# A change to a kernel

A Trainium2 kernel in raw Bass. Each change is traced through the code before it is run; then its result is given, and at the end why.

## The kernel

This version passes the check below. Parts that the changes do not touch are left out, as marked.

~~~python
from contextlib import ExitStack
import concourse.bass as bass
from concourse import mybir
F32 = mybir.dt.float32
I32 = mybir.dt.int32
U16 = mybir.dt.uint16
BF16 = mybir.dt.bfloat16
F16 = mybir.dt.float16
ALU = mybir.AluOpType
ACT = mybir.ActivationFunctionType
AX = mybir.AxisListType
P = 128
ds = bass.ds
def graph_layer(nc, x, src, dst, W_w, W_b, a_w, a_b, Wq, Wkv, Wproj, bproj, router_w, w1, b1, w2, b2, out):
    N, D = x.shape
    E = src.shape[0]
    X = router_w.shape[0]
    H = 8
    DH = D // H
# ... lines 20 to 25 left out
    assert EFULL == P - 1 and EREST > 0
# ... lines 27 to 37 left out
    for a, z in COLS:
        BATCH.append(BATCH[-1] + (z - a) // NC)
# ... lines 40 to 51 left out
    assert QT * P * CH + P < 32768 and BC // 2 <= P and BC % 2 == 0
    assert TT <= 256 and N <= 7 * 1024 and CW * W <= 512
    U7 = max(u for u in range(1, 8) if W % u == 0)
    TW = D + 2
# ... lines 56 to 62 left out
    with ExitStack() as ctx:
# ... lines 64 to 70 left out
        def part(*shape):
# ... lines 72 to 75 left out
            assert place[0] <= W * TW
# ... lines 77 to 94 left out
        assert free + 6 * NB * P <= 2 * W * P
# ... lines 96 to 99 left out
        x_rows = [big[:, free + n * 2 * (D + 1):free + (n + 1) * 2 * (D + 1)].rearrange("p (j c) -> p j c", j=2)
                  for n in range(2)]
        assert X * D <= 4 * PE_ * D and free + 4 * (D + 1) <= 2 * W * P
# ... lines 103 to 107 left out
        wwx = sb("wwx", [P, 2, TW])
        wkvT = sb("wkvT", [P, 2, 2 * D])
# ... lines 110 to 114 left out
        ident = sb("ident", [P, P])
        onesf = sb("onesf", [P, P])
        before = sb("before", [P, P])
# ... lines 118 to 132 left out
        for k in (TT, P, P, P):
            hots.append([])
            for _ in range(2):
                hots[-1].append(big[:, free:free + k * NC // 2].bitcast(F16).rearrange("p (i r u) -> p i r u", i=NC // 2, u=2))
                free += k * NC // 2
        assert free <= 2 * W * P
# ... lines 139 to 147 left out
        assert T % 2 == 0
# ... lines 149 to 192 left out
        def piece(*shape, dt=F32, of=None):
            n = 1
            for k in shape:
                n *= k
            size = n if dt in (F32, I32) else -(-n // 2)
            a, at[0] = at[0], at[0] + size
            assert at[0] <= SCR
            v = scr[:, a:a + size]
            if dt is not F32:
                v = v.bitcast(dt)[:, 0:n]
            if len(shape) > 1:
                names = [f"d{k}" for k in range(len(shape))]
                v = v.rearrange(f"p ({' '.join(names)}) -> p {' '.join(names)}", **dict(zip(names, shape)))
            return v
        def pairs(a, n, of=None):
            if of is None:
# ... lines 209 to 214 left out
        assert TG * P <= T + T // 2 and TG <= 8 and TT <= 4 * NG
        HC = BC // 2
        srank, si, ai, bi = piece(BC), piece(BC, dt=I32), piece(BC, dt=I32), piece(BC, dt=I32)
        th, ph = piece(BC, dt=F16), piece(BC, dt=F16)
        colt = piece(2, W, dt=F16)[0:HC]
        vi, vhi, vlo = (piece(BC, dt=I32)[0:W] for _ in range(3))
        vh, vl = (piece(BC, dt=F16)[0:W] for _ in range(2))
        lbd, lbc = piece(W)[0:W], piece(1)[0:W]
        chunks = piece(W, dt=I32)
        chunkf, total, delta = piece(W), piece(W), piece(W)
        steps_ = piece(W + 1)
        adst, asrc, wbb, bpb, prod = piece(D), piece(D), piece(TW), piece(D), piece(D)
# ... lines 227 to 229 left out
        xn = [piece(D + 1) for _ in range(XR)]
        TR = 4
# ... lines 232 to 234 left out
        assert TR * TW + XR * D <= 10 * D
# ... lines 236 to 239 left out
        assert NBL * TT <= T
        node = piece(T, dt=I32)
        startw, stw, inw = (tiles[0:64, T + T // 2 + TT + n * NG:T + T // 2 + TT + (n + 1) * NG] for n in range(3))
        assert TT + 3 * NG <= 4 * NG + 2
        at[0] = 0
        Shi = [piece(NC // 2, P, 2, dt=F16) for _ in range(2)]
        Slo = [piece(NC // 2, P, 2, dt=F16) for _ in range(2)]
        U = piece(D + 1)
        extra = at[0]
        x_cols = [piece(2, 2 * P) for _ in range(2)]
        ev, rv = piece(2, 2 * P), piece(2, 2 * P)
# ... lines 251 to 257 stand in the diff
        place[0] = 0
        G = part(GR, GT, TW)
        Gh = work[:, 0:GR * GT * TW].bitcast(F16).rearrange("p (r j c) -> p r j c", r=GR, j=GT)
        def tiled(n=1):
            return part(n * NC * P // 2).bitcast(F16)
        hot = [tiled().rearrange("p (i r u) -> p i r u", i=NC // 2, u=2) for _ in range(2)]
        V = tiled().rearrange("p (i r u) -> p i r u", i=NC // 2, u=2)
        OT = tiled().rearrange("p (j e) -> p j e", j=ST)
        hh = part(D)
        extra = place[0]
        mm_ = part(2, D)
        qd = part(2, 2 * P)
# ... lines 270 to 280 stand in the diff
        mloc = sb("mloc", [P, GS])
        mx = sb("mx", [P, 2, GS + 1])
        cc = sb("cc", [P, GS])
        dR = sb("dR", [P, 2, GS])
        gg = sb("gg", [P, 4, GS])
        s1 = sb("s1", [P, ST])
        s2 = sb("s2", [P, ST])
        s3 = sb("s3", [P, ST])
# ... lines 289 to 299 left out
        bank = [ctx.enter_context(nc.psum_tensor(f"bank{n}", [P, 512], F32)) for n in range(8)]
        loaded = {n: sem("loaded_" + n) for n in ("edges", "neighbours", "x", "raw", "weights", "experts0", "experts1", "b2", "list")}
# ... lines 302 to 307 left out
        (s_hot, s_col, s_colsb, s_base, s_v, s_rank, s_max, s_b, s_a, s_a1, s_a2, s_perm, s_rec, s_dest,
         s_turned, s_list) = (sem("s_" + k) for k in (
             "hot", "col", "colsb", "base", "v", "rank", "max", "b", "a", "a1", "a2", "perm", "rec", "dest",
             "turned", "list"))
# ... lines 312 to 315 left out
        (n_xn, n_xt, n_xnT, n_wh, n_fd, n_hi, n_less, n_lo, n_bias, n_sum, n_mean, n_var, n_ones) = (
            sem("n_" + k) for k in ("xn", "xt", "xnT", "wh", "fd", "hi", "less", "lo", "bias", "sum", "mean", "var",
# ... lines 318 to 326 left out
        (k_ps, k_raw, k_kk, k_sum, g_sb, g_ps, g_T, c_psum, c_mask, c_ksum, c_mps, c_m) = (
            sem(k) for k in ("k_ps", "k_raw", "k_kk", "k_sum", "g_sb", "g_ps", "g_T", "c_psum", "c_mask", "c_ksum",
                             "c_mps", "c_m"))
        a_q, a_raw, a_qT, a_den, a_rec, a_rt, a_rsb, a_ex, a_qd, a_pj, a_x = (
            sem("a_" + k) for k in ("q", "raw", "qT", "den", "rec", "rt", "rsb", "ex", "qd", "pj", "x"))
# ... lines 332 to 343 left out
        assert NG <= 512
        NB0 = 10
        NODE_AT = {NB0 + w * (BATCH[-1] - 1 - NB0) // (W - 1): w for w in range(W)}
        assert len(NODE_AT) == W and max(NODE_AT) < BATCH[-1]
        BASES_AT = 4
        assert BATCH[1] > NB0 > BASES_AT
        VT = bank[0][:, :].bitcast(F16)
        def spread_of(s):
            return bank[2][:, 0:2 * ST].rearrange("p (j c) -> p j c", c=2)
        PW = -(-W // 2)
        of_pair = [min(2, W - 2 * p) for p in range(PW)]
        EARLY, FIRST_EARLY = 6, 3
# ... lines 356 to 362 stand in the diff
            return 7 if p % 2 == 0 else (4 if p < EARLY else 1)
        NBAT = -(-W // NB)
        of_batch = [min(NB, W - NB * b) for b in range(NBAT)]
        F_AT, at_ = [], max(A_AT) + 9
        for b in range(NBAT):
            whole = -(-(NB * b + of_batch[b]) * NG // (W - 1)) if b + 1 < NBAT else NG
# ... lines 369 to 374 stand in the diff
        S_END = max(ADD_AT) + 1
        FIRST = {F_AT[b]: b for b in range(NBAT)}
        def slot(b, e):
            return b * X + e
        def halves(b):
            return [(j, min(2, of_batch[b] - j)) for j in range(0, of_batch[b], 2)]
        HALF0 = [0]
        for b in range(NBAT):
            HALF0.append(HALF0[-1] + X * len(halves(b)))
        def half_index(b, e, h):
            return HALF0[b] + e * len(halves(b)) + h
        Y_BANK = (7, 1)
# ... lines 387 to 392 left out
        def _(sp):
            a = FROM
            for n, (arr, buf) in enumerate(((src, srci), (dst, dsti))):
# ... lines 396 to 410 left out
            sp.dma_start(wwx[:, :, 0:D], W_w.rearrange("(h p) c -> p h c", p=P)).then_inc(loaded["weights"], 16)
# ... lines 412 to 440 left out
            def turned_rows(load, p):
                for j in range(of_pair[p]):
# ... lines 443 to 446 left out
            def node_rows(p):
                for j in range(of_pair[p]):
                    w = 2 * p + j
                    sp.dma_start(x_rows[p % 2][:, j, :], normed_rows[w * P:(w + 1) * P, :]
# ... lines 451 to 463 left out
            sp.dma_start(listed_t[:, 0:full, :, :].rearrange("p g e c -> p g (e c)"),
                         binned[0:full * P * (P // CH), :].rearrange("(g p k) c -> p g (k c)", p=P, k=P // CH)
                         ).then_inc(loaded["list"], 16)
            if T % P:
                sp.dma_start(listed_t[0:T % P, full, :, :].rearrange("p e c -> p (e c)"),
                             binned[full * P * (P // CH):DUMP, :].rearrange("(p k) c -> p (k c)", k=P // CH)
                             ).then_inc(loaded["list"], 16)
# ... lines 471 to 473 left out
            for s in range(-1, NS):
# ... lines 475 to 487 left out
                    if n > 1:
                        sp.wait_ge(w_hi, n - 1)
                        sp.wait_ge(w_lo, n - 1)
                    sp.dma_start(stages[n % 2], wn[e:e + PE_].rearrange("e (h p) f -> p e h f", p=P)
                                 ).then_inc(loaded[f"experts{n % 2}"], 16)
                if s == B2_AT:
                    sp.wait_ge(w_hi, 2 * PIECES)
                    sp.wait_ge(w_lo, 2 * PIECES)
# ... lines 496 to 503 stand in the diff
                    turned_rows(PW + p, p)
            wid = sp.alloc_register("wid_out")
            for b in range(NBAT):
                sp.wait_ge(m_add, half_index(b, X - 1, len(halves(b)) - 1) + 1)
                for j in range(of_batch[b]):
                    r = b * NB + j
                    if r < W - 1:
                        sp.reg_load(wid, wids[0:1, r:r + 1])
# ... lines 512 to 515 left out
            for i in range(2):
                sp.wait_ge(m_out[i], 16 * sum(of_batch[i::2]))
        @block.gpsimd
        def _(pool):
# ... lines 520 to 532 left out
            pool.memset(ident[:, :], 0.0).then_inc(masks, 1)
# ... lines 534 to 541 left out
            pool.affine_select(out=ident[:, :], in_=ident[:, :], compare_op=ALU.not_equal, fill=1.0, base=0,
# ... lines 543 to 550 left out
            for b, (a, z) in enumerate(COLS):
                n = (z - a) // 2
                pool.wait_ge(s_v, b + 1)
                if b:
                    pool.wait_ge(s_max, -(-(COLS[b - 1][1] - COLS[b - 1][0]) // CW) + sum(
                        -(-(zz - aa) // CW) for aa, zz in COLS[:b - 1]))
                for k, of in enumerate((vh, vl)):
                    pool.dma_start(vrow[k:k + 1, 0:2 * n * W].rearrange("a (w c) -> a w c", w=W),
                                   of[:, 0:2 * n]).then_inc(s_row[b % 2], 16)
# ... lines 560 to 580 left out
        def _(act):
            for n, o in enumerate((wqT[:, :, 0:P], wqT[:, :, P:D], wkvT[:, :, 0:P], wkvT[:, :, P:2 * P],
                                   wkvT[:, :, 2 * P:3 * P], wkvT[:, :, 3 * P:4 * P], wpT[:, :, 0:P],
                                   wpT[:, :, P:D])):
                act.wait_ge(wt_ps, n + 1)
                act.copy(o, bank[n][:, 0:D].rearrange("p (h c) -> p h c", h=2)).then_inc(wt_sb, 1)
            act.wait_ge(wt_ps, 9)
            act.copy(rwT[:, :, :], bank[0][:, 0:2 * X].rearrange("p (h c) -> p h c", h=2)).then_inc(wt_sb, 1)
            act.copy(b1c[:, :, :], bank[0][:, 2 * X:4 * X].rearrange("p (h e) -> p h e", h=2)).then_inc(wt_sb, 1)
            act.wait_ge(consts, CONSTS)
            act.activation(lessh[:, :], ident[:, :], ACT.Copy, scale=-1.0).then_inc(n_ones, 1)
# ... lines 592 to 608 left out
            def normed(i):
# ... lines 610 to 613 left out
                if i < XR:
                    act.copy(xn[r][:, D:D + 1], valid[:, 0:1])
                if i == W - 1:
                    act.copy(xn[r][:, D:D + 1], valid[:, i:i + 1])
                act.activation(xn[r][:, 0:D], xs[:, i, :], ACT.Identity, bias=nb[:, i:i + 1], scale=rs[:, i:i + 1]
                               ).then_inc(n_xn, 1)
            def turned_norm(i):
# ... lines 621 to 624 left out
                act.copy(xnT[i % XR], bank[3][:, 0:D].rearrange("p (h c) -> p h c", h=2)).then_inc(n_xnT, 1)
            def node_row(i):
                act.wait_ge(n_wh, i + 1)
                of, q = bank[6 + i % 2], i % TR
                if i >= TR:
                    act.wait_ge(table_out[q], 16 * (i // TR))
                else:
                    act.copy(tabh[q][:, D:D + 1], valid[:, 0:1])
                    act.activation(tabh[q][:, D + 1:D + 2], valid[:, 0:1], ACT.Copy, scale=0.0)
                act.copy(tabh[q][:, 0:D], of[:, 0:D]).then_inc(n_hi, 1)
                act.activation(tab[q][:, D + 1:D + 2], of[:, D:D + 1], ACT.Copy, scale=valid[:, i:i + 1])
                act.copy(fdc[:, i:i + 1], of[:, D:D + 1])
                act.copy(frc[:, i:i + 1], of[:, D + 1:D + 2]).then_inc(n_fd, 1)
            def rest_row(i):
                act.wait_ge(n_less, i + 1)
                act.copy(tabh[i % TR][:, D + 2:2 * D + 2], bank[6 + i % 2][:, 0:D]).then_inc(n_lo, 1)
# ... lines 641 to 644 left out
            for b in range(NBL):
# ... lines 646 to 656 left out
                for k in range(2):
                    ins = act.copy(recs[:, b, :, k], bank[4 + k][:, 0:TT])
                ins.then_inc(s_rec, 1)
            rest_row(W - 1)
            act.activation(started[:, 5:6], epsc[:, :], ACT.Exp)
            def keys_raw(p):
                n = of_pair[p] * D
# ... lines 664 to 667 left out
                act.activation(e_, bank[key_bank(p)][:, 0:n], ACT.Exp)
                act.activation(r_, bank[key_bank(p)][:, 0:n], ACT.Relu).then_inc(k_raw, 1)
# ... lines 670 to 678 left out
            def exps(s):
# ... lines 680 to 682 left out
                act.activation(w4[:, :], s3[:, :], ACT.Exp)
                act.activation(w4h[:, :], s3[:, :], ACT.Exp).then_inc(e_w4, 1)
# ... lines 685 to 696 left out
            def change(s):
                act.wait_ge(e_dR, s + 1)
                if s > 3:
                    act.wait_ge(e_U, GS * (s - 3))
                for k in range(GS):
                    g = GS * s + k
                    ins = act.activation(gg[:, s % 4, k:k + 1], dR[:, s % 2, k:k + 1], ACT.Exp, bias=cut[:, g:g + 1])
                ins.then_inc(e_gg, 1)
# ... lines 705 to 723 stand in the diff
                act.activation(sdb[:, 0:n], mvb[:, 0:n, 1], ACT.Sqrt, bias=epsc[:, :]).then_inc(m_sd, 1)
            wid = act.alloc_register("wid_norm")
            def norms(b, h):
                act.wait_ge(m_rs, b + 1)
                if b and h == 0:
                    act.wait_ge(m_xt, 2 * b if b < NBAT else 0)
                if b > 1 and h == 0:
                    act.wait_ge(m_out[b % 2], 16 * sum(of_batch[b % 2:b:2]))
# ... lines 732 to 740 left out
            def norm_hi(b, h):
                j, n = halves(b)[h]
                act.wait_ge(m_xt, sum(len(halves(k)) for k in range(b)) + h + 1)
                if b > 1 and h == 0:
                    act.wait_ge(m_up, slot(b - 1, 0))
                act.copy(x2p[b % 2][0][:, :, j * P:(j + n) * P],
                         bank[2][:, :].rearrange("p (h n) -> p h n", h=2)[:, :, 0:n * P]).then_inc(m_xhi, 1)
            def softmax(b):
                n = of_batch[b]
                act.wait_ge(m_diff, b + 1)
                act.activation(ex[:, 0:n, :], lg[:, 0:n, :], ACT.Exp).then_inc(m_ex, 1)
# ... lines 752 to 759 left out
            def hidden_hi(b, e):
# ... lines 761 to 764 left out
                act.copy(hTp[0][:, k % 2, :, 0:n * P], hT[:, :, 0:n * P]).then_inc(m_hi, 1)
            def weights_hi(n):
                act.wait_ge(loaded[f"experts{n % 2}"], 16 * (n // 2 + 1))
                e = n % PIECES * PE_
                act.copy(wparts[n // PIECES * 2][:, e:e + PE_, :, :], stages[n % 2]).then_inc(w_hi, 1)
            for s in range(-2, S_END):
# ... lines 771 to 786 left out
                if s + 2 < NS:
                    one_hot_turned(s + 2)
                    if s in UP_AT:
                        act.activation(ready[:, s:s + 1], epsc[:, :], ACT.Exp)
                if s - 2 in A_AT:
                    reciprocals_sb(A_AT[s - 2])
                for p in K_AT.get(s, ()):
                    keys_raw(p)
                if s == CTX_AT + 2:
                    act.wait_ge(g_ps, 1)
                    act.copy(GsT, bank[7][:, :].rearrange("p (c d) -> p c d", c=2)).then_inc(g_T, 1)
# ... lines 798 to 805 stand in the diff
                    norms(FIRST[s + 3], 0)
                if s + 2 in FIRST and of_batch[FIRST[s + 2]] > 2:
                    norms(FIRST[s + 2], 1)
        @block.tensor
        def _(pe):
            pe.wait_ge(consts, CONSTS)
            pe.wait_ge(loaded["raw"], 16 * 5)
            for n in range(8):
                for h in range(2):
                    mm = pe.transpose(bank[n][:, h * P:(h + 1) * P], wraw[:, n, h * P:(h + 1) * P], ident[:, :])
                mm.then_inc(wt_ps, 1)
            pe.wait_ge(wt_sb, 1)
            for h in range(2):
                pe.transpose(bank[0][:, h * X:(h + 1) * X], rws[:, h * P:(h + 1) * P], ident[0:X, 0:X])
                mm = pe.transpose(bank[0][:, (2 + h) * X:(3 + h) * X], b1r[:, h * P:(h + 1) * P], ident[0:X, 0:X])
# ... lines 821 to 865 left out
            def permuted(b):
                if b:
                    pe.wait_ge(s_rec, b)
                for n in range(BATCH[b], BATCH[b + 1]):
# ... lines 870 to 874 left out
                    for j in range(NC):
                        for k, A in enumerate((A1, A2)):
# ... lines 877 to 882 left out
            def turn_norm(i):
# ... lines 884 to 886 left out
                for h in range(2):
                    mm = pe.transpose(bank[3][:, h * P:(h + 1) * P], xn[i % XR][:, h * P:(h + 1) * P], ident[:, :])
                mm.then_inc(n_xt, 1)
            def table_row(i):
# ... lines 891 to 893 left out
                of = bank[6 + i % 2][:, 0:TW]
                pe.matmul(of, onesq[:, :], brow[:, :], start=True, stop=False)
                for h in range(2):
                    mm = pe.matmul(of, xnT[i % XR][:, h, :], wwx[:, h, :], start=False, stop=(h == 1))
# ... lines 898 to 921 left out
            pe.transpose(bank[6][0:1, 0:P], cmax[:, :], ident[:, :]).then_inc(c_ps, 1)
            pe.wait_ge(c_in, 2)
            pe.matmul(bank[6][:, 0:1], onesf[0:1, :], c1[:, :], start=True, stop=True).then_inc(c_ps, 1)
            pe.transpose(bank[7][0:W, 0:P], frc[:, :], ident[:, :]).then_inc(c_ps, 1)
            def keys(p):
                pe.wait_ge(cols_in[p % 2], 16 * sum(of_pair[p % 2:p + 1:2]))
                if p > 1:
                    pe.wait_ge(k_raw, p - 1)
                for j in range(of_pair[p]):
                    for h in range(2):
                        mm = pe.matmul(bank[key_bank(p)][:, j * D:(j + 1) * D], x_cols[p % 2][:, h, j * P:(j + 1) * P],
                                       wkvT[:, h, 0:D], start=(h == 0), stop=(h == 1))
                mm.then_inc(k_ps, 1)
            def key_sums(p):
                pe.wait_ge(k_kk, p + 1)
                pe.wait_ge(x_rows_in[p % 2], 16 * sum(of_pair[p % 2:p + 1:2]))
                for j in range(of_pair[p]):
                    for h in range(2):
                        mm = pe.matmul(bank[5 + h][:, 0:D + 1], kk[p % 2][:, j, h * P:(h + 1) * P], x_rows[p % 2][:, j, :],
                                       start=(p + j == 0), stop=(p == PW - 1), skip_group_check=True)
# ... lines 942 to 948 left out
            pe.wait_ge(loaded["list"], 16 * LISTS)
# ... lines 950 to 974 left out
            def spread(s):
                if s - 2 + 2 in FIRST or s - 2 + 1 in FIRST:
                    b = FIRST[s] if s in FIRST else FIRST[s - 1]
                    pe.wait_ge(m_xlo, sum(len(halves(k)) for k in range(b + 1)) - (s in FIRST and of_batch[b] > 2)
# ... lines 979 to 985 left out
                for j in range(ST):
                    g = GS * s + j // GT
                    of = spread_of(s)[:, j, :]
                    pe.matmul(of, OT[:, j, :], prA[:, g + 1, :], start=True, stop=False)
                    mm = pe.matmul(of, OT[:, j, :], prB[:, g + 1, :], start=False, stop=True)
                mm.then_inc(e_EX, 1)
            def total(g):
# ... lines 993 to 996 left out
                of = bank[3 + g % 2]
                for j in range(GT):
                    n = g % GS * GT + j
                    hi, lo = (S[s % 2][:, n // 2, :, n % 2] for S in (Shi, Slo))
                    pe.matmul(of[:, 0:D + 1], hi, Gh[:, r, j, 0:D + 1], start=(j == 0), stop=False)
                    pe.matmul(of[:, 0:D], hi, Gh[:, r, j, D + 2:2 * D + 2], start=False, stop=False)
                    mm = pe.matmul(of[:, 0:D + 1], lo, Gh[:, r, j, 0:D + 1], start=False, stop=(j == GT - 1))
                mm.then_inc(e_A, 1)
            def contexts(n):
                if n == 1:
                    pe.wait_ge(g_sb, 1)
                    pe.wait_ge(k_raw, PW)
                    for c in range(2):
                        for h in range(2):
                            mm = pe.transpose(bank[7][:, c * D + h * P:c * D + (h + 1) * P],
                                              Gs[:, h, c * P:(c + 1) * P], ident[:, :])
                    mm.then_inc(g_ps, 1)
                if n == 3:
                    pe.wait_ge(g_T, 1)
                    for h in range(2):
                        for c in range(2):
                            mm = pe.matmul(bank[5][:, h * P:(h + 1) * P], wkvT[:, c, D + h * P:D + (h + 1) * P],
                                           GsT[:, c, h * P:(h + 1) * P], start=(c == 0), stop=(c == 1))
                    mm.then_inc(c_psum, 1)
# ... lines 1021 to 1024 left out
                    mm.then_inc(c_mps, 1)
            def queries(p):
                load, n = PW + p, of_pair[p] * P
                mine = [of_pair[k % PW] for k in range(load + 1) if k % 2 == load % 2]
                pe.wait_ge(cols_in[load % 2], 16 * sum(mine))
                if p:
                    pe.wait_ge(a_raw, p)
                for o in range(2):
                    for h in range(2):
# ... lines 1034 to 1074 stand in the diff
                pe.wait_ge(m_x2, NB * b + j + n)
                pe.wait_ge(e_s3, scored(u))
                done = sum(len(halves(k)) for k in range(b)) + h
                if done:
                    pe.wait_ge(m_xlo, done)
                if b and h == 0:
                    pe.wait_ge(m_lcopy, b)
                for i in range(n):
                    for c in range(2):
                        mm = pe.transpose(bank[2][:, c * D + i * P:c * D + (i + 1) * P],
                                          x2[:, j + i, c * P:(c + 1) * P], ident[:, :])
                mm.then_inc(m_xt, 1)
            PAIRS = ((0, 0), (0, 1), (1, 0))
            def logits(b, u):
                pe.wait_ge(m_xlo, sum(len(halves(k)) for k in range(b + 1)))
                pe.wait_ge(e_s3, scored(u))
                for j in range(of_batch[b]):
                    for h in range(2):
                        for m, (pw, px) in enumerate(PAIRS):
# ... lines 1094 to 1096 left out
            def up(b, e):
                k, n = slot(b, e), of_batch[b]
                pe.wait_ge(m_xlo, sum(len(halves(i)) for i in range(b + 1)))
                if k:
                    pe.wait_ge(m_g, 2 * k)
                for f in range(2):
                    for h in range(2):
                        for m, (pw, px) in enumerate(PAIRS):
# ... lines 1105 to 1108 left out
            def down(b, e, h):
# ... lines 1110 to 1114 left out
                for c in range(n):
                    of = bank[Y_BANK[i % 2]][:, c * D:(c + 1) * D]
                    pe.matmul(of, onesq[:, :], b2p[:, e * D:(e + 1) * D], start=True, stop=False)
                    for f in range(2):
                        for m, (ph, pw) in enumerate(PAIRS):
                            mm = pe.matmul(of, hTp[ph][:, k % 2, f, (j + c) * P:(j + c + 1) * P], w2p[pw][:, e, f, :],
                                           start=False, stop=(f == 1 and m == 2))
                mm.then_inc(m_y, 1)
            pe.wait_ge(indexed, 1)
            for s in range(-2, S_END):
                if s == F_AT[0]:
                    pe.wait_ge(b_parts, 1)
                if 0 <= s < NS:
                    for g in range(GS * s, GS * s + GS // 2):
                        total(g)
# ... lines 1130 to 1136 stand in the diff
                    norm_turned(FIRST[s + 2], 0, s)
                if s + 1 in FIRST:
                    norm_turned(FIRST[s + 1], len(halves(FIRST[s + 1])) - 1, s)
                if s in FIRST:
                    logits(FIRST[s], s)
                if s in UP_AT:
# ... lines 1143 to 1151 stand in the diff
                    spread(s + 2)
                if s in DOWN_AT and len(halves(DOWN_AT[s][0])) > 1:
                    down(*DOWN_AT[s], 1)
                for p in K_AT.get(s, ())[1:]:
                    keys(p)
                for p in K_AT.get(s - 1, ()):
                    key_sums(p)
# ... lines 1159 to 1168 stand in the diff
            def link(ins):
                steps[0] += 1
                ins.then_inc(dv, 1)
                dve.wait_ge(dv, steps[0])
            def pause():
                dve.memset(idle[:, :], 0.0)
            def rest(n):
                dve.memset(rested[:, n:n + 1], 0.0)
            dve.memset(srci[FROM:P, EREST:EC], (W + 1) * P).then_inc(padded, 1)
# ... lines 1178 to 1182 left out
            assert 8 * ECP <= W * BC
# ... lines 1184 to 1188 left out
            def one_hots(b, first=0, end=W):
                a, z = COLS[b]
                if b > 1 and first == 0:
                    dve.wait_ge(s_max, sum(-(-(zz - aa) // CW) for aa, zz in COLS[:b - 1]))
# ... lines 1193 to 1198 left out
            dve.scalar_tensor_tensor(ranks[:, :], ident[:, :], 32768.0, before[:, :], ALU.mult, ALU.add)
            dve.tensor_copy(ladder[:, :], before[:, :])
            dve.tensor_copy(identh[:, :], ident[:, :])
# ... lines 1202 to 1206 left out
            link(dve.scalar_tensor_tensor(v2f, i3, 256.0, i2, ALU.mult, ALU.add))
# ... lines 1208 to 1213 left out
            def bases(b):
# ... lines 1215 to 1221 left out
                link(dve.tensor_tensor_scan(lb[:, b, 1:W + 1], onesf[:, 0:W], chunkf, 0.0, ALU.mult, ALU.add))
                link(dve.memset(lb[:, b, 0:1], 0.0))
                link(dve.scalar_tensor_tensor(lbd, lb[0:W, b, 0:W], float(CH), ident[0:W, 0:W], ALU.mult, ALU.mult))
# ... lines 1225 to 1235 left out
            for n, a in enumerate((adst, asrc)):
                for h in range(2):
                    link(dve.tensor_tensor(prod, wwx[:, h, 0:D], a, ALU.mult))
                    link(dve.tensor_reduce(wwx[:, h, D + n:D + n + 1], prod, AX.X, ALU.add))
                link(dve.tensor_tensor(prod, wbb[:, 0:D], a, ALU.mult))
                link(dve.tensor_reduce(wbb[:, D + n:D + n + 1], prod, AX.X, ALU.add))
            for parts, of in ((brow[:, :], wbb), (bprow[:, :], bpb)):
                link(dve.memset(parts, 0.0))
                link(dve.tensor_copy(parts[0:1, :], of[0:1, :]))
                link(dve.tensor_copy(parts[32:33, :], of[32:33, :]))
                last = dve.tensor_tensor(parts[32:33, :], of[32:33, :], parts[32:33, :], ALU.subtract)
# ... lines 1247 to 1254 left out
            def dests_of(b):
# ... lines 1256 to 1260 left out
                link(dve.tensor_scalar(steps_[:, W:W + 1], delta[:, W - 1:W], -1.0, float(DUMP + b * QT * P),
                                       ALU.mult, ALU.add))
# ... lines 1263 to 1265 left out
                link(dve.tensor_tensor(cmp, cmp, steps_.rearrange("p (a w) -> p a w", a=1).to_broadcast([P, QT, W + 1]),
                                       ALU.mult))
# ... lines 1268 to 1277 left out
            def tile_order():
                dve.wait_ge(prefix, 1)
                link(dve.tensor_copy(ntc[0:W, :], bank[2][0:W, 0:1]))
                link(dve.scalar_tensor_tensor(keyc[0:W, :], ident[0:W, W - 1:W], 4096.0, ntc[0:W, :], ALU.mult, ALU.add))
                link(dve.tensor_scalar(order[0:W, :], keyf[0:W, :], keyc[0:W, :], None, ALU.is_equal))
                link(dve.tensor_tensor(order[0:W, :], order[0:W, :], before[0:W, 0:W], ALU.mult))
# ... lines 1284 to 1286 left out
                link(dve.tensor_tensor(less[0:W, :], less[0:W, :], ntf[0:W, :], ALU.mult))
# ... lines 1288 to 1290 left out
                dve.tensor_scalar(less[0:W, :], ident[0:W, 0:W], tsc[0:W, :], None, ALU.mult).then_inc(ntc_done, 1)
            def tile_bases():
                dve.wait_ge(prefix, 2)
                link(dve.tensor_scalar(base[:, :], bank[2][:, 64:64 + W], float(GC), None, ALU.mult))
# ... lines 1295 to 1298 left out
            def tile_starts():
                link(dve.tensor_scalar(stw[0:W, :], inw[0:W, :], tsc[0:W, :], None, ALU.is_ge))
                link(dve.scalar_tensor_tensor(stw[0:W, :], inw[0:W, :], tec[0:W, :], stw[0:W, :], ALU.is_lt, ALU.mult))
# ... lines 1302 to 1304 left out
            for b, (a, z) in enumerate(COLS):
                chunks_b = range(0, z - a, CW)
                for k_, c in enumerate(chunks_b):
# ... lines 1308 to 1333 left out
                link(dve.scalar_tensor_tensor(th[:, 0:m], si[:, 0:m], float(CH), bi[:, 0:m], ALU.mult, ALU.add))
                for n in range(BATCH[b], BATCH[b + 1]):
# ... lines 1336 to 1340 left out
                    if n == NB0 - 1:
                        dve.wait_ge(std_done, 1)
                        link(dve.reciprocal(rs[:, :], sd[:, :]))
                        dve.tensor_tensor(nb[:, :], nb[:, :], rs[:, :], ALU.mult).then_inc(rstd_done, 1)
# ... lines 1345 to 1351 left out
                    dve.tensor_tensor(A1[n % 2], Ah[n % 2], pairs(v1h[:, c:c + NC], P, 1), ALU.mult
                                      ).then_inc(s_a1, 1)
                    dve.tensor_tensor(A2[n % 2], Ah[n % 2], pairs(v2h[:, c:c + NC], P, 1), ALU.mult
# ... lines 1355 to 1364 left out
            def keys_one(p):
                n = of_pair[p]
# ... lines 1367 to 1379 left out
            link(dve.scalar_tensor_tensor(col, col, 1024.0, one, ALU.mult, ALU.add))
            link(dve.tensor_scalar(row16, node, -1.0, None, ALU.add))
            link(dve.tensor_scalar(node, node, 1, float(W * P - 1), ALU.is_lt, ALU.mult))
# ... lines 1383 to 1386 left out
            link(dve.tensor_copy(eh.rearrange("p (h f) -> p h f", h=H),
                                 ident[0:H, 0:H].rearrange("p (h a) -> p h a", a=1).to_broadcast([H, H, DH])))
# ... lines 1389 to 1400 left out
            def edge_scores(s):
# ... lines 1402 to 1407 left out
                dve.scalar_tensor_tensor(s2[:, :], s1[:, :], ALPHA, s1[:, :], ALU.mult, ALU.max).then_inc(e_s2, 1)
# ... lines 1409 to 1415 left out
            def weights(s):
# ... lines 1417 to 1420 left out
                dve.tensor_tensor(Shi[s % 2], hot[s % 2], pairs(w4h[:, :], P, 1), ALU.mult)
                dve.wait_ge(e_w4l, s + 1)
                dve.tensor_tensor(Slo[s % 2], hot[s % 2], pairs(w4l[:, :], P, 1), ALU.mult).then_inc(e_S, 1)
            def values(s):
# ... lines 1425 to 1428 left out
                dve.tensor_tensor(V, hot[s % 2], pairs(fdp[:, s % 2, :], P, 1), ALU.mult).then_inc(e_V, 1)
            def shifts(s):
# ... lines 1431 to 1441 left out
                dve.scalar_tensor_tensor(prA[:, g + 1:g + GS + 1, 1], cc[:, :], ALPHA, cc[:, :], ALU.mult, ALU.max
# ... lines 1443 to 1448 left out
            def add_up(g):
# ... lines 1450 to 1453 left out
                dve.scalar_tensor_tensor(U, U, gg[:, g // GS % 4, g % GS:g % GS + 1], bank[3 + g % 2][:, 0:D + 1],
                                         ALU.mult, ALU.add).then_inc(e_U, 1)
            def window_end(g):
                with dve.If(dve.snap(last_group) == g + 1):
# ... lines 1458 to 1465 left out
                    dve.reciprocal(rd[:, :], dn[:, :]).then_inc(f_rd, 1)
                    dve.wait_ge(f_rd, w + 1)
                    dve.tensor_scalar(hh, U[:, 0:D], rd[:, :], 0.0, ALU.mult, ALU.max).then_inc(f_hh, 1)
                    dve.wait_ge(f_hh, w + 1)
                    x_w = xs[:, ds(dve.snap(wid, min_val=0, max_val=W - 1), 1), :].rearrange("p a c -> p (a c)")
                    dve.tensor_tensor(x_w, x_w, hh, ALU.add).then_inc(f_x, 1)
                    dve.reg_add(window, window, 1)
            def windows_added():
                dve.wait_ge(f_x, dve.snap(window, min_val=0, max_val=W) + 1)
# ... lines 1475 to 1488 stand in the diff
                    for h in range(2):
                        last = dve.tensor_copy(Gs[:, h, :], bank[5 + h][:, 0:D + 1])
                    last.then_inc(g_sb, 1)
                    dve.wait_ge(g_sb, 1)
                    link(dve.memset(sums_k, 0.0))
                    for h in range(2):
                        n_ = H // 2
                        last = dve.tensor_scalar(sums_k[:, h, h * n_:(h + 1) * n_],
                                                 heads.rearrange("p (i f) -> p i f", i=n_)[:, :, 0],
                                                 Gs[:, h, D:D + 1], None, ALU.mult)
                    last.then_inc(c_ksum, 1)
                if n == 3:
                    dve.wait_ge(c_psum, 1)
                    for h in range(2):
                        last = dve.tensor_tensor(ctxT[:, h, :], bank[5][:, h * P:(h + 1) * P], heads[:, :], ALU.mult)
                    last.then_inc(c_mask, 1)
# ... lines 1505 to 1514 stand in the diff
                windows_added()
                dve.wait_ge(a_pj, p + 1)
                dve.tensor_tensor(x_p, x_p, bank[7][:, 0:n * D].rearrange("p (j c) -> p j c", j=n), ALU.add
                                  ).then_inc(a_x, 1)
                dve.wait_ge(a_x, p + 1)
            def norm_stats(b):
                n = of_batch[b]
                windows_added()
# ... lines 1523 to 1534 left out
            def norm_scales(b):
# ... lines 1536 to 1539 left out
                link(dve.reciprocal(rsb[:, 0, 0:n], sdb[:, 0:n]))
                dve.tensor_scalar(rsb[:, 1, 0:n], rsb[:, 0, 0:n], 1.0, None, ALU.add)
                link(dve.scalar_tensor_tensor(rsb[:, 2, 0:n], mvb[:, 0:n, 0], -1.0, rsb[:, 0, 0:n], ALU.mult, ALU.mult))
                dve.memset(started[:, 0:1], 0.0).then_inc(m_rs, 1)
            def norm_lo(b, h):
                j, n = halves(b)[h]
                dve.wait_ge(m_xhi, sum(len(halves(k)) for k in range(b)) + h + 1)
# ... lines 1547 to 1555 left out
            def route(b):
# ... lines 1557 to 1566 left out
                link(dve.tensor_tensor(o1, o1, keys, ALU.mult))
                link(dve.tensor_reduce(k_, o1, AX.X, ALU.max))
                link(dve.tensor_tensor(o1, keys, wide(k_), ALU.is_equal))
                link(dve.scalar_tensor_tensor(s_, o1, -3e38, l_, ALU.mult, ALU.add))
                link(dve.tensor_reduce(t_, s_, AX.X, ALU.max))
                link(dve.tensor_tensor(o2, s_, wide(t_), ALU.is_equal))
                link(dve.tensor_tensor(o2, o2, keys, ALU.mult))
# ... lines 1574 to 1576 left out
            def combine(b):
# ... lines 1578 to 1583 left out
                link(dve.reciprocal(r_, t_))
                link(dve.tensor_tensor(s_, e_, wide(r_), ALU.mult))
                link(dve.tensor_tensor(s_, s_, o1, ALU.mult))
                link(dve.tensor_reduce(t_, s_, AX.X, ALU.add))
                link(dve.tensor_scalar(t_, t_, 1e-12, None, ALU.max))
                link(dve.reciprocal(r_, t_))
                dve.tensor_tensor(comb[:, b % 2, 0:n, :], s_, wide(r_), ALU.mult).then_inc(m_comb, 1)
# ... lines 1591 to 1596 left out
            def add(b, e, h):
# ... lines 1598 to 1604 left out
                for c in range(n):
                    a_ = acc[b % 2][:, j + c, :]
                    ins = dve.scalar_tensor_tensor(a_, bank[Y_BANK[i % 2]][:, c * D:(c + 1) * D], comb[:, b % 2, j + c, e:e + 1],
                                                   a_, ALU.mult, ALU.add)
# ... lines 1609 to 1614 left out
            for s in range(-2, S_END):
                if 0 <= s + 1 < NS:
                    edge_scores(s + 1)
                if s + 2 < NS:
                    one_hots_of(s + 2)
                if 0 <= s + 1 < NS:
                    weights(s + 1)
                if s + 2 < NS:
                    values(s + 2)
                if 0 <= s < NS:
# ... lines 1625 to 1634 stand in the diff
                    norm_lo(FIRST[s + 2], 0)
                if s + 1 in FIRST:
                    norm_lo(FIRST[s + 1], len(halves(FIRST[s + 1])) - 1)
                if s in FIRST:
                    logits_copied(FIRST[s])
                if s + 2 < NS:
                    shifts(s + 2)
                if s in ADD_AT and len(halves(ADD_AT[s][0])) > 1:
# ... lines 1643 to 1656 stand in the diff
                    norm_stats(FIRST[s + 5])
                if s + 4 in FIRST:
                    norm_scales(FIRST[s + 4])
                if s in FIRST:
                    route(FIRST[s])
                if s in UP_AT:
                    split(*UP_AT[s])
                if s - 2 in P_AT:
                    weights_lo(P_AT[s - 2])
                contexts(s - CTX_AT)
                if s == B2_AT + 1:
# ... lines 1668 to 1674 left out
def kernel(**inputs):
# ... lines 1676 to 1681 left out
    for name in _INS:
        a = _np.ascontiguousarray(inputs[name])
        arrays[f"in_{name}_dram"] = a
        args.append(nc.dram_tensor(f"in_{name}_dram", a.shape, _mybir.dt.from_np(a.dtype), kind="ExternalInput").ap())
    shape = inputs['x'].shape
    args.append(nc.dram_tensor("out_dram", shape, _mybir.dt.float32, kind="ExternalOutput").ap())
    graph_layer(nc, *args)
    return _run(nc, [arrays], core_ids=[0]).results[0]["out_dram"]
~~~

## The check

Each version is built for the chip and then run in the instruction-level simulator with its race detector on. The run must end, and the outputs must be finite and agree with the reference within bounds. A version can fail by a data race, a semaphore race, a deadlock, NaN or inf, wrong values, a read of memory that it has not written, or a refusal by the build. The simulator fills memory that was never written with NaN and refuses most reads of bytes that still belong to an earlier tile. The race detector takes semaphore waits and drains, with what follows from them, as order. Queue order serves between TensorE's matmuls and transposes, except in the row-tile case below; on another engine it does not order a compute instruction's write after an earlier compute instruction's read, whatever the distance. It also counts as data races, when nothing orders them, two engines on one PSUM bank and 32-partition quadrant, reads included; two matmuls from different row tiles of one tiling mode into one bank and quadrant; and two Pool instructions in which different Q7 cores both read or both write the same 16 partitions, the cores being counted from each operand's start partition. A wait on an engine's compute instruction covers its earlier compute instructions. Most reads of SBUF or PSUM bytes last written under another tensor's name are refused, padding included.

## Change 1, to the kernel above

~~~diff
--- before.py
+++ after.py
@@ -251,7 +251,7 @@
         q_ = [piece(2, 2 * P) for _ in range(2)]
         eh = piece(2 * P)[0:H]
         sums_k = piece(2, H)
-        rec = piece(2 * H)
+        rec = piece(4 * H)
         at[0] = extra
         x2p = [[piece(2, NB * P, dt=F16) for _ in range(2)] for _ in range(2)]
         x2 = piece(NB, D)
@@ -270,11 +270,17 @@
         Gs = part(2, D + 1)
         GsT = part(2, D)
         ctxT = qd[:, :, 0:P]
+        ev, rv, qd, q_ = [ev], [rv], [qd], list(q_)
+        spare = wkvT.rearrange("p h c -> p (h c)")
+        for n, of in enumerate((ev, rv)):
+            of.append(spare[:, n * 2 * D:(n + 1) * 2 * D].rearrange("p (h n) -> p h n", h=2))
+        qd.append(wwx.rearrange("p h c -> p (h c)")[:, 0:2 * D].rearrange("p (h n) -> p h n", h=2))
+        q_ += [v.rearrange("p j c -> p (j c)")[:, 0:2 * D].rearrange("p (h n) -> p h n", h=2) for v in x_rows]
         KEYS_AT = 4 * 4 * D
         evs, rvs, kk = ([big[:, KEYS_AT + (2 * k + n) * 2 * D:KEYS_AT + (2 * k + n + 1) * 2 * D].rearrange(
             "p (j c) -> p j c", j=2) for n in range(2)] for k in range(3))
         assert KEYS_AT >= 10 * D and KEYS_AT + 12 * D <= 2 * WE
-        recT = Gs.rearrange("p h c -> p (h c)")[0:H, 0:2 * P]
+        recT = Gs.rearrange("p h c -> p (h c)")[0:H, 0:4 * P]
         place[0] = extra
         acc = [part(NB, D) for _ in range(2)]
         fdp = sb("fdp", [P, 2, ST], F16)
@@ -356,7 +362,10 @@
         K_AT = {s: range(EARLY + 2 * s + 2, min(EARLY + 2 * s + 4, PW)) for s in range(-1, -(-(PW - EARLY) // 2) - 1)}
         CTX_AT = max(K_AT) + 2
         A_FROM = CTX_AT + 4
-        A_AT = {A_FROM + p: p for p in range(PW)}
+        QW = -(-PW // 2)
+        A_AT = {A_FROM + u: u for u in range(QW)}
+        def pairs_of(u):
+            return range(2 * u, min(2 * u + 2, PW))
         P_AT = {CTX_AT + 1 + 2 * n: n for n in range(2 * PIECES)}
         B2_AT = max(P_AT) + 4
         def key_bank(p):
@@ -369,6 +378,7 @@
             at_ = max(at_, (min(whole, NG) - 1) // GS + 6)
             F_AT.append(at_)
             at_ += X
+        assert F_AT[0] > B2_AT + 1
         UP_AT = {F_AT[b] + e: (b, e) for b in range(NBAT) for e in range(X)}
         DOWN_AT = {t + 1: k for t, k in UP_AT.items()}
         ADD_AT = {t + 2: k for t, k in UP_AT.items()}
@@ -496,8 +506,7 @@
                     for n in (0, 32):
                         sp.dma_start(stageb[n:n + 1, :], b2.rearrange("(a e) d -> a (e d)", a=1)
                                      ).then_inc(loaded["b2"], 16)
-                if s + 1 in A_AT:
-                    p = A_AT[s + 1]
+                for p in pairs_of(A_AT[s + 1]) if s + 1 in A_AT else ():
                     sp.wait_ge(k_ps, PW)
                     if p > 1:
                         sp.wait_ge(a_q, p - 1)
@@ -705,19 +714,20 @@
             def queries_raw(p):
                 n = of_pair[p] * P
                 act.wait_ge(a_q, p + 1)
-                if p:
-                    act.wait_ge(a_qT, p)
+                if p > 1:
+                    act.wait_ge(a_qT, p - 1)
                 else:
                     act.wait_ge(k_kk, PW)
+                    act.wait_ge(c_psum, 1)
                 of = bank[5][:, :].rearrange("p (h n) -> p h n", h=2)[:, :, 0:n]
-                act.activation(ev[:, :, 0:n], of, ACT.Exp)
-                act.activation(rv[:, :, 0:n], of, ACT.Relu).then_inc(a_raw, 1)
-            def reciprocals_sb(p):
-                n = of_pair[p] * P
-                act.wait_ge(a_rt, p + 1)
-                if p:
-                    act.wait_ge(a_ex, p)
-                act.copy(recT[:, 0:n], bank[1][0:H, P:P + n]).then_inc(a_rsb, 1)
+                act.activation(ev[p % 2][:, :, 0:n], of, ACT.Exp)
+                act.activation(rv[p % 2][:, :, 0:n], of, ACT.Relu).then_inc(a_raw, 1)
+            def reciprocals_sb(u):
+                act.wait_ge(a_rt, u + 1)
+                if u:
+                    act.wait_ge(a_ex, 2 * u)
+                n = sum(of_pair[p] for p in pairs_of(u)) * P
+                act.copy(recT[:, 0:n], bank[1][0:H, 0:n]).then_inc(a_rsb, 1)
             def norm_scale(b):
                 n = of_batch[b]
                 act.wait_ge(m_ag, NB * b + n)
@@ -798,8 +808,8 @@
                 if s == CTX_AT + 5:
                     act.wait_ge(c_mps, 1)
                     act.copy(mm_, bank[6][:, :].rearrange("p (h o) -> p h o", h=2)).then_inc(c_m, 1)
-                if s in A_AT:
-                    queries_raw(A_AT[s])
+                for p in pairs_of(A_AT[s]) if s in A_AT else ():
+                    queries_raw(p)
                 if s - 1 in P_AT:
                     weights_hi(P_AT[s - 1])
                 if s + 3 in FIRST:
@@ -1034,41 +1044,48 @@
                         mm = pe.matmul(bank[5][:, o * D:o * D + n], wqT[:, h, o * P:(o + 1) * P],
                                        x_cols[load % 2][:, h, 0:n], start=(h == 0), stop=(h == 1))
                 mm.then_inc(a_q, 1)
-            def denominators(p):
-                pe.wait_ge(a_qT, p + 1)
+            def denominators(u):
+                pe.wait_ge(a_qT, pairs_of(u)[-1] + 1)
                 pe.wait_ge(c_ksum, 1)
-                if p:
-                    pe.wait_ge(a_rsb, p)
-                for j in range(of_pair[p]):
-                    for h in range(2):
-                        mm = pe.matmul(bank[1][:, j * H:(j + 1) * H], q_[p % 2][:, h, j * P:(j + 1) * P],
-                                       sums_k[:, h, :], start=(h == 0), stop=(h == 1))
+                if u:
+                    pe.wait_ge(a_rec, u)
+                    pe.wait_ge(a_x, pairs_of(u - 1)[0])
+                for p in pairs_of(u):
+                    for j in range(of_pair[p]):
+                        at_ = (p % 2 * 2 + j) * H
+                        for h in range(2):
+                            mm = pe.matmul(bank[7][:, at_:at_ + H], q_[p % 4][:, h, j * P:(j + 1) * P],
+                                           sums_k[:, h, :], start=(h == 0), stop=(h == 1))
                 mm.then_inc(a_den, 1)
-            def reciprocals_turned(p):
-                pe.wait_ge(a_rec, p + 1)
-                for j in range(of_pair[p]):
-                    mm = pe.transpose(bank[1][0:H, (1 + j) * P:(2 + j) * P], rec[:, j * H:(j + 1) * H], ident[:, :])
+            def reciprocals_turned(u):
+                pe.wait_ge(a_rec, u + 1)
+                if u:
+                    pe.wait_ge(a_rsb, u)
+                for j in range(sum(of_pair[p] for p in pairs_of(u))):
+                    mm = pe.transpose(bank[1][0:H, j * P:(j + 1) * P], rec[:, j * H:(j + 1) * H], ident[:, :])
                 mm.then_inc(a_rt, 1)
             def expanded(p):
                 n = of_pair[p] * P
-                pe.wait_ge(a_rsb, p + 1)
+                pe.wait_ge(a_rsb, p // 2 + 1)
                 if p:
                     pe.wait_ge(a_qd, p)
                 else:
                     pe.wait_ge(c_m, 1)
                 for h in range(2):
-                    mm = pe.matmul(bank[6][:, h * D:h * D + n], eh[:, h * P:(h + 1) * P], recT[:, 0:n],
-                                   start=True, stop=True)
+                    mm = pe.matmul(bank[6][:, h * D:h * D + n], eh[:, h * P:(h + 1) * P],
+                                   recT[:, p % 2 * 2 * P:p % 2 * 2 * P + n], start=True, stop=True)
                 mm.then_inc(a_ex, 1)
             def projected(p):
                 pe.wait_ge(a_qd, p + 1)
                 if p:
                     pe.wait_ge(a_x, p)
+                if p // 2 + 1 < QW:
+                    pe.wait_ge(a_rec, p // 2 + 2)
                 for j in range(of_pair[p]):
                     of = bank[7][:, j * D:(j + 1) * D]
                     pe.matmul(of, onesq[:, :], bprow[:, :], start=True, stop=False)
                     for h in range(2):
-                        mm = pe.matmul(of, qd[:, h, j * P:(j + 1) * P], mm_[:, h, :], start=False, stop=(h == 1))
+                        mm = pe.matmul(of, qd[p % 2][:, h, j * P:(j + 1) * P], mm_[:, h, :], start=False, stop=(h == 1))
                 mm.then_inc(a_pj, 1)
             def norm_turned(b, h, u):
                 j, n = halves(b)[h]
@@ -1130,7 +1147,7 @@
                 for p in K_AT.get(s, ())[0:1]:
                     keys(p)
                 if s - 3 in A_AT:
-                    expanded(A_AT[s - 3])
+                    expanded(2 * A_AT[s - 3])
                 if s - 2 in A_AT:
                     denominators(A_AT[s - 2])
                 if s + 2 in FIRST and of_batch[FIRST[s + 2]] > 2:
@@ -1143,9 +1160,13 @@
                     up(*UP_AT[s])
                 if s + 2 < NS:
                     turn(s + 2)
+                for p in pairs_of(A_AT[s])[0:1] if s in A_AT else ():
+                    queries(p)
                 if 0 <= s < NS:
                     for g in range(GS * s + GS // 2, GS * (s + 1)):
                         total(g)
+                for p in pairs_of(A_AT[s - 3])[1:] if s - 3 in A_AT else ():
+                    expanded(p)
                 if s in DOWN_AT:
                     down(*DOWN_AT[s], 0)
                 if s + 2 < NS:
@@ -1159,10 +1180,12 @@
                 contexts(s - CTX_AT)
                 if s - 2 in A_AT:
                     reciprocals_turned(A_AT[s - 2])
-                if s in A_AT:
-                    queries(A_AT[s])
                 if s - 3 in A_AT:
-                    projected(A_AT[s - 3])
+                    projected(2 * A_AT[s - 3])
+                for p in pairs_of(A_AT[s])[1:] if s in A_AT else ():
+                    queries(p)
+                for p in pairs_of(A_AT[s - 3])[1:] if s - 3 in A_AT else ():
+                    projected(p)
         @block.vector
         def _(dve):
             steps = [0]
@@ -1475,14 +1498,14 @@
             def queries_one(p):
                 n = of_pair[p] * P
                 dve.wait_ge(a_raw, p + 1)
-                if p > 1:
-                    dve.wait_ge(a_qd, p - 1)
-                dve.scalar_tensor_tensor(q_[p % 2][:, :, 0:n], ev[:, :, 0:n], 1.0, rv[:, :, 0:n], ALU.min, ALU.add
+                if p > 3:
+                    dve.wait_ge(a_qd, p - 3)
+                dve.scalar_tensor_tensor(q_[p % 4][:, :, 0:n], ev[p % 2][:, :, 0:n], 1.0, rv[p % 2][:, :, 0:n], ALU.min, ALU.add
                                          ).then_inc(a_qT, 1)
-            def reciprocals(p):
-                n = of_pair[p] * H
-                dve.wait_ge(a_den, p + 1)
-                dve.reciprocal(rec[:, 0:n], bank[1][:, 0:n]).then_inc(a_rec, 1)
+            def reciprocals(u):
+                n = sum(of_pair[p] for p in pairs_of(u)) * H
+                dve.wait_ge(a_den, u + 1)
+                dve.reciprocal(rec[:, 0:n], bank[7][:, 0:n]).then_inc(a_rec, 1)
             def contexts(n):
                 if n == 0:
                     dve.wait_ge(k_sum, PW)
@@ -1505,10 +1528,10 @@
             def divided(p):
                 n = of_pair[p] * P
                 dve.wait_ge(a_ex, p + 1)
-                if p:
-                    dve.wait_ge(a_pj, p)
+                if p > 1:
+                    dve.wait_ge(a_pj, p - 1)
                 of = bank[6][:, :].rearrange("p (h n) -> p h n", h=2)[:, :, 0:n]
-                dve.scalar_tensor_tensor(qd[:, :, 0:n], of, 1e6, q_[p % 2][:, :, 0:n], ALU.min, ALU.mult).then_inc(a_qd, 1)
+                dve.scalar_tensor_tensor(qd[p % 2][:, :, 0:n], of, 1e6, q_[p % 4][:, :, 0:n], ALU.min, ALU.mult).then_inc(a_qd, 1)
             def mixed(p):
                 n = of_pair[p]
                 x_p = xs[:, 2 * p:2 * p + n, :]
@@ -1625,10 +1648,14 @@
                     for g in range(GS * s, GS * s + GS // 2):
                         add_up(g)
                         window_end(g)
-                if s - 4 in A_AT:
-                    mixed(A_AT[s - 4])
+                for p in pairs_of(A_AT[s - 4])[1:] if s - 4 in A_AT else ():
+                    mixed(p)
+                if s - 2 in A_AT:
+                    reciprocals(A_AT[s - 2])
                 if s - 3 in A_AT:
-                    divided(A_AT[s - 3])
+                    divided(2 * A_AT[s - 3])
+                for p in pairs_of(A_AT[s - 1])[0:1] if s - 1 in A_AT else ():
+                    queries_one(p)
                 if s in ADD_AT:
                     add(*ADD_AT[s], 0)
                 if s + 2 in FIRST and of_batch[FIRST[s + 2]] > 2:
@@ -1643,14 +1670,16 @@
                     add(*ADD_AT[s], 1)
                 for p in K_AT.get(s - 1, ()):
                     keys_one(p)
-                if s - 2 in A_AT:
-                    reciprocals(A_AT[s - 2])
-                if s - 1 in A_AT:
-                    queries_one(A_AT[s - 1])
+                for p in pairs_of(A_AT[s - 1])[1:] if s - 1 in A_AT else ():
+                    queries_one(p)
+                for p in pairs_of(A_AT[s - 3])[1:] if s - 3 in A_AT else ():
+                    divided(p)
                 if 0 <= s < NS:
                     for g in range(GS * s + GS // 2, GS * (s + 1)):
                         add_up(g)
                         window_end(g)
+                if s - 3 in A_AT:
+                    mixed(2 * A_AT[s - 3])
                 if s - 1 in FIRST:
                     combine(FIRST[s - 1])
                 if s + 5 in FIRST:
~~~

### Trace

1. Hunks in order.
- `rec = piece(4 * H)`: scratch column count for reciprocals.
- `ev, rv, qd` become two-slot lists (second slots in `wkvT` and `wwx`). `q_` becomes four slots, two of them in `x_rows`. `recT` widens to `4 * P`.
- `QW`, `A_AT` now map a step to a stage u of two pairs; `pairs_of` is new.
- `assert F_AT[0] > B2_AT + 1` is new.
- SP: the turned-row load loops over both pairs of the next stage.
- ACT: `queries_raw` waits on `a_qT` p-1 and on `c_psum`, and uses slot p%2. `reciprocals_sb(u)` copies bank 1 columns 0:n.
- PE: `denominators(u)` goes to bank 7 with waits on `a_rec` and `a_x`; `reciprocals_turned(u)` goes to bank 1. `expanded` and `projected` get new waits, and their places in the step move.
- DVE: `queries_one` uses `q_[p % 4]` and waits `a_qd` p-3. `reciprocals(u)` reads bank 7. `divided` uses two `qd` slots. The calls are reordered.

2. Sizes. `recT` takes 4P = 512 of the row of `Gs`, which holds 2(D+1). ST-independent uses such as `bank[n][:, 0:D]` split by `(h c)` with h=2 and 2P columns give D = 256, so the row is 514 and the view fits. `wwx` has 2(D+2) = 516 columns and 512 are taken. `wkvT` has 2·2D = 1024 columns; slots n = 0 and 1 take 0:512 and 512:1024. Each `x_rows` slot has 2(D+1) = 514 columns. `rec` grows by 2H = 16 words. The left-out space sums see 64 bytes more at this piece, which is small.

3. Do the new slots overwrite live weights? `ev[1]` and `rv[1]` are in `wkvT`. The last printed read there is `contexts(3)`, ending in `c_psum`. ACT in `queries_raw(0)` and `(1)` executes `act.wait_ge(c_psum, 1)` before writing slot 1. `Gs` under `recT` was last read by the transposes before `g_ps`, and ACT waited on `g_ps` before copying `GsT`. `x_rows` is read by `key_sums`, and DVE waits `k_sum` at PW in `contexts(0)`. These are ordered.

4. Bank 7 sharing, on stage numbers. At step s with v = s-3-A_FROM, PE runs `expanded(2v)`, then `denominators(v+1)`. The latter waits `a_rec` ≥ v+1 and `a_x` ≥ 2v, which means `mixed(2v-1)` has read bank 7. `projected(2v)` then waits `a_rec` ≥ v+2, so `reciprocals(v+1)` has read columns 0:4H. For v=0: `denominators(1)` waits `a_rec` ≥ 1 and `a_x` ≥ 0, and `projected(0)` waits `a_rec` ≥ 2. At the last stage `p // 2 + 1 < QW` is false, but the previous stage's projection already waited for QW. No conflict is left open between these functions.

5. Bank 1 and `recT`. `reciprocals_turned(u)` waits `a_rsb` ≥ u, so the copy of the previous stage is done. `reciprocals_sb(u)` waits `a_ex` ≥ 2u, so both expansions of stage u-1 have read `recT`. The offsets in `expanded`, `p % 2 * 2 * P`, agree with the transposes at `j * P`, since an even pair that an odd pair follows has two tiles.

6. Slots of `qd`. `divided(p)` writes `qd[p % 2]` after `a_pj` ≥ p-1, which means `projected(p-2)` is done. That matches two slots.

7. Slots of `q_`. `queries_one(p)` overwrites `q_[p % 4]`, last read by `divided(p-4)`. `divided(0)` brings `a_qd` to 1, so `divided(p-4)` brings it to p-3. `if p > 3: dve.wait_ge(a_qd, p - 3)` is the right count. The question is whether the producer comes earlier in the same Vector stream.

8. DVE order in step s, in the printed text:
- second pair of stage s-4: `mixed`
- stage s-2: `reciprocals`
- first pair of stage s-3: `divided(2v)`
- first pair of stage s-1: `queries_one(2v+4)`
- later, second pair of stage s-1: `queries_one(2v+5)`
- only then, second pair of stage s-3: `divided(2v+1)`
- `mixed(2v)` after the second half of the groups.

9. First trips.
- Step A_FROM+1: `queries_one(0)` and `queries_one(1)`, no `a_qd` wait.
- Step A_FROM+2: `queries_one(2)` and `queries_one(3)`, no wait since p > 3 is false.
- Step A_FROM+3: stage s-3 is 0 and stage s-1 is 2. `divided(0)` runs and `a_qd` becomes 1. `queries_one(4)` waits `a_qd` ≥ 1, which is met. `queries_one(5)` waits `a_qd` ≥ 2. The second increment belongs to `divided(1)`, which stands after this wait in the same Vector program.

10. Could something else raise `a_qd`? The printed increment is the `.then_inc(a_qd, 1)` of `divided`, one per call. Every printed call of `divided` is in the Vector loop: `divided(2 * A_AT[s - 3])` and the `[1:]` loop. At step A_FROM+3 only the first has been passed, and `A_AT` has no earlier stage. The value stays at 1 while the wait wants 2.

11. Does pair 5 exist? `K_AT` is built over `range(-1, -(-(PW - EARLY) // 2) - 1)` with EARLY = 6, and `CTX_AT = max(K_AT) + 2` needs it nonempty, so PW ≥ 7. Then QW ≥ 4, stage 2 holds pairs 4 and 5, and the call is made. The step also has to be inside the loop, and stage 2's own later calls need s beyond A_FROM+3.

12. What halts with it: PE `expanded(1)` has its `a_qd` ≥ 1 and can finish, and `projected(0)` can run. `projected(1)` waits `a_qd` ≥ 2 and stops PE. ACT then lacks PE results. Nothing clears or bypasses the Vector wait.

13. Other waits before that point. PE `queries(2u+1)` needs `a_raw` of pair 2u. ACT `queries_raw(2u)` needs `queries_one(2u-2)`, which DVE reaches early in the same step. DVE's `reciprocals(v+1)` needs `denominators(v+1)`, issued after `expanded(2v)` and before the queries. These do not cycle earlier. The added assertion on `F_AT[0]` rests partly on left-out lines and shapes, so it stays a small risk of a build refusal.

14. Weighing. Buffer and bank reuse closes in the printed lines. The one fault found is certain on every schedule: Vector waits in `queries_one(5)` for an increment that its own later `divided(1)` would make. Forecast: the run stops in a deadlock at step A_FROM+3, with no output compared.

Verdict before the run: it deadlocks (chance of passing: 3 in 100).

### Result

The version deadlocked.

~~~text
DeadlockException: Deadlock detected!
simulate(): machine quiescent with 9 timeline(s) still parked — deadlock:
  Core 0: DVE waits for an instruction of its own.
  The program has branches, so an instruction said to be still to come may never run.
  Core 0: DVE is stuck at I-30345 (TensorScalarPtr, kernel.py:1503): a_qd (Sem199) is 1 and must be >= 2. DVE I-30347 (TensorScalarPtr, kernel.py:1534) would add 1, but comes 1 instruction after this wait, on the same engine; 23 more instructions would add to it.
  Core 0: PE is stuck at I-13784 (EventSemaphore, just before kernel.py:1086): a_qd (Sem199) is 1 and must be >= 2. DVE I-30347 (TensorScalarPtr, kernel.py:1534) would add 1, but comes 1 instruction after I-30345, where DVE is stuck; 23 more instructions would add to it.
  Core 0: SP is stuck at I-625 (DMACopy, kernel.py:454): a_q (Sem191) is 8 and must be >= 9. PE I-13839 (Matmult, kernel.py:1044) would add 1, but comes 47 instructions after I-13784, where PE is stuck; 16 more instructions would add to it.
  Core 0: ACT is stuck at I-5971 (Activation, kernel.py:723): a_qT (Sem193) is 5 and must be >= 6. DVE I-30345 (TensorScalarPtr, kernel.py:1503) would add 1, but DVE is stuck at it; 19 more instructions would add to it.
  Core 0: PL is stuck at I-2007 (RegisterMove, just before kernel.py:586): e_A (Sem224) is 72 and must be >= 73. PE I-13798 (Matm
~~~

## Trying a fix

Step 9 found this fault: DVE at kernel.py:1503 is `queries_one(5)`, with `a_qd` at 1 and 2 wanted, and the line 1534 instruction is `divided(1)`, one instruction later. The repair must put the second `divided` before the second `queries_one`; lowering the count would expose slot 1 of `q_`.

~~~diff
--- before.py
+++ after.py
@@ -1671,8 +1671,8 @@
                 for p in K_AT.get(s - 1, ()):
                     keys_one(p)
+                for p in pairs_of(A_AT[s - 3])[1:] if s - 3 in A_AT else ():
+                    divided(p)
                 for p in pairs_of(A_AT[s - 1])[1:] if s - 1 in A_AT else ():
                     queries_one(p)
-                for p in pairs_of(A_AT[s - 3])[1:] if s - 3 in A_AT else ():
-                    divided(p)
                 if 0 <= s < NS:
                     for g in range(GS * s + GS // 2, GS * (s + 1)):
~~~

`divided(2v+1)` needs `a_ex` from `expanded(2v+1)`, which PE reaches without `queries_one(2v+5)`; `queries(2v+6)` before it needs only the previous step's `a_raw`. Its increment then meets the `a_qd` wait of `queries_one(2v+5)`. No count or space changes. The remaining risk is a fault that the deadlock hid: the last single pair, the shared `x_rows` bytes, or a wait in left-out lines. None shows in the printed text, so passing is likely. Chance of passing: 88 in 100.

The patched version passed the check.

The run confirms, for these inputs and the paths taken, that the program ends, draws no race report and gives right values; the patched version was not run on a chip. The patch cures the fault with both slot waits kept. It gives up issuing the second `queries_one` ahead of the second `divided`, so that call now also waits behind `a_ex`. The forecast's "needs only the previous step's `a_raw`" is false: `queries` also waits on `cols_in[load % 2]`.

## Why change 1 failed

The rule: an engine works through its waits in program order, so a count that only its own later call supplies never comes. It follows from the code, with the Trainium skill's PSUM page, which calls the VectorE queue strict FIFO. By both, a chip would hang too (not run).

Before the change, one pair went through per step, and `divided(p - 2)` stood above `queries_one(p)` in the same step, so its wait for `a_qd` ≥ p-1 was always met.

The trace in hindsight. Steps 8 to 10 decided it: call order, then `a_qd` at 1 against 2.

Step 12, "ACT then lacks PE results", is false. `a_q` is 8, so PE had delivered pair 7. ACT waits for `a_qT` ≥ 6, which the Vector engine's `queries_one(5)` sets.

Step 3, "`Gs` under `recT` was last read by the transposes", leaves a reader unnamed. The Vector engine also reads `Gs[:, h, D:D + 1]`, ordered by `c_ksum` before `a_den`. Step 3 also never followed earlier readers of `wwx`, under `qd[1]`; the patched version passed with that slot in use.

The result settles step 13's doubt: the program built, so the `F_AT[0]` assertion held. The counts give PW = 25 (1 + 1 + 23 for `a_qd`), so QW is 13 and step 11's pair 5 exists.

To carry over. When a pipelined stage is widened to several items and its calls are reordered, take each wait whose count comes only from the waiting engine's own calls, as with the slot-reuse wait here, and check that the call which completes the count stands earlier in that engine's program, for the second item as well as the first.
